# A change to a kernel

A Trainium2 kernel in raw Bass. Each change is traced through the code before it is run; then its result is given, and at the end why.

## The inputs

From the reference program:

~~~python
kernel_name = 'mk_gnn_preln_d1_gnn_r16_673c24'
~~~

The reference program's inputs, by name, type and shape:

~~~text
x: float32 [1024, 512]
src: int32 [16384]
dst: int32 [16384]
L0_gnn_cond: float32 [16, 256, 512]
L0_gnn_bn_w: float32 [512]
L0_gnn_bn_b: float32 [512]
L0_gnn_gcn_in_w: float32 [512, 512]
L0_gnn_gcn_in_b: float32 [512]
L0_gnn_gcn_out_w: float32 [512, 512]
L0_gnn_gcn_out_b: float32 [512]
L0_gnn_Wq: float32 [4, 512, 512]
L0_gnn_Wk: float32 [4, 512, 512]
L0_gnn_Wv: float32 [4, 512, 512]
L0_gnn_Wo: float32 [4, 512, 512]
L0_gnn_ln2_w: float32 [4, 512]
L0_gnn_ln2_b: float32 [4, 512]
L0_gnn_ln3_w: float32 [4, 512]
L0_gnn_ln3_b: float32 [4, 512]
L0_gnn_geglu_w: float32 [4, 512, 4096]
L0_gnn_geglu_b: float32 [4, 4096]
L0_gnn_ffo_w: float32 [4, 2048, 512]
L0_gnn_ffo_b: float32 [4, 512]
~~~

## The kernel

This version passes the check below. Parts that the changes do not touch are left out, as marked.

~~~python
import concourse.bass as bass
from concourse import mybir
from contextlib import ExitStack
def gnn_preln_kernel(
    nc: bass.Bass,
    x: bass.AP,
    src: bass.AP,
    dst: bass.AP,
    condT: bass.AP,
    pieces: bass.AP,
    cols: bass.AP,
    rows: bass.AP,
    out: bass.AP,
):
# ... lines 15 to 24 left out
    NT, KC = N // P, D // P
    GROUPS = condT.shape[0]
# ... lines 27 to 73 left out
    with ExitStack() as ctx:
# ... lines 75 to 128 left out
        (h,), (oh_s, oh_d, iota0, iota1, shift, minus, before, ones16, ind, ge, per_col, need_row) = overlay(
            [("h", [P, NT, D], f32)],
            [("oh_s", [P, RING, P], f16), ("oh_d", [P, RING, HALF], f16), ("iota0", [P, SLOTS + 1], f16),
             ("iota1", [P, HALF], f16), ("shift", [P, HALF], f16), ("minus", [P, P], f16),
             ("before", [P, P], f16), ("ones16", [P, P], f16), ("ind", [P, NT, P], f16),
             ("ge", [P, SLOTS], f16), ("per_col", [P, NT], f16), ("need_row", [P, P], f16)])
# ... lines 135 to 242 left out
        ps = ctx.enter_context(nc.psum_tensor("ps", [P, 8, 512], f32))
# ... lines 244 to 290 left out
        s_mm, mx_ok, exp_ok, rinv_ok, pn_ok = (sem("s_mm"), sem("mx_ok"), sem("exp_ok"), sem("rinv_ok"),
# ... lines 292 to 295 left out
        q_mm, q_ok, qb_hi_ok, qb_ok, qb_zero = (sem("q_mm"), sem("q_ok"),
                                                       sem("qb_hi_ok"), sem("qb_ok"), sem("qb_zero"))
        o_part_ok = sem("o_part_ok")
        o_hi_ok, o_ok, wo_mm, h_att, z3_ok, h_bias = (sem("o_hi_ok"), sem("o_ok"), sem("wo_mm"),
                                                      sem("h_att"), sem("z3_ok"), sem("h_bias"))
# ... lines 301 to 307 left out
        t_ok, t_hi_ok, t_lo_ok, x12_mm = sem("t_ok"), sem("t_hi_ok"), sem("t_lo_ok"), sem("x12_mm")
# ... lines 309 to 324 left out
        KEYS, VALUES = 0, 1
# ... lines 326 to 409 left out
        def _(sp):
# ... lines 411 to 453 left out
            def layer(l, first=False, last=False):
# ... lines 455 to 472 left out
                else:
                    for g in range(1, GROUPS):
                        load_blocks(g, range(BLOCKS), STEPS * kv_set(l, g - 1, VALUES))
# ... lines 476 to 533 left out
        def _(pool):
# ... lines 535 to 617 left out
            def cond_low(g, j):
                pool.wait_ge(c_hi, BLOCKS * g + j + 1)
                pool.tensor_tensor(cb[:, j, 1], cond_source(g, j), bits(cb[:, j, 0]), ALU.subtract).then_inc(c_lo, 1)
# ... lines 621 to 656 left out
            cond_low(0, 0)
            cond_sum(0, 3)
            cond_low(0, 1)
            first_rsqrt(0)
            pool.wait_ge(z2_ok, FIRST)
            for j in range(2, 5):
                cond_low(0, j)
            pool.wait_ge(x2_ok, FIRST)
            for j in range(5, BLOCKS):
                cond_low(0, j)
            for l in range(L):
                def f_low(q, s, half, c):
                    pool.wait_ge(f_hi_ok, 32 * l + 4 * q + s + 1)
                    pool.tensor_tensor(f_lo[q % 2][:, c, half * HALF:(half + 1) * HALF], ff[:, s % 2, :],
                                       bits(f_hi[q % 2][:, c, half * HALF:(half + 1) * HALF]),
                                       ALU.subtract).then_inc(f_ok, 1)
                def down_low(q):
                    r = DOWN_PIECE[q]
                    w_low(FIRST_PIECES + PIECES * l + r, r % 2, down_place(0, q), down_place(1, q))
                def ahead_low(q):
                    if l < L - 1:
                        attn_low(KEYS, q, l + 1)
                    else:
                        r = KEY_PIECE[q]
                        w_low(FIRST_PIECES + PIECES * l + r, r % 2, gcn_place(0, q), gcn_place(1, q))
                def up_low(r):
                    w_low(FIRST_PIECES + PIECES * l + r, r, up_place(0, r), up_place(1, r))
                def set_low(q, c):
                    r = set_piece(q, c)
                    hi, lo = set_place(0, c), set_place(1, c)
                    full_set = (q, c) == (1, 0)
                    if not full_set:
                        pool.wait_ge(s_ok, 4 * (short_set(l, q, c) + 1))
                    pool.wait_ge(a_hi_ok, SETS * l + 2 * (q - 1) + c + 1)
                    pool.tensor_tensor(lo[:, 0:3, :], stage[:, r % 2, 256:1024].rearrange("p (b n) -> p b n", n=256),
                                       bits(hi[:, 0:3, :]), ALU.subtract)
                    pool.wait_ge(w_hi_ok, FIRST_PIECES + PIECES * l + r + 1)
                    if full_set:
                        pool.tensor_tensor(lo[:, A21, :], stage[:, r % 2, 0:256], bits(hi[:, A21, :]),
                                           ALU.subtract).then_inc(w_ok, 1)
                    else:
                        pool.tensor_tensor(lo[:, 3:7, :], sums_s[:, :, :], bits(hi[:, 3:7, :]),
                                           ALU.subtract).then_inc(w_ok, 1)
                first_rsqrt(2 * l + 1)
                pool.wait_ge(z2_ok, 2 * FIRST * l + 2 * FIRST)
                if l == 0:
                    pool.wait_ge(agg_mm, NT)
                    pool.wait_ge(low_out, 32)
                kv_low(l, 0, KEYS, 0)
                zero_q()
                pool.wait_ge(x2_ok, 2 * FIRST * l + 2 * FIRST)
                for n in range(1, 3):
                    kv_low(l, 0, KEYS, n)
                attn_low(VALUES, 1, l)
                if l == 0:
                    for n in range(3):
                        cond_sum(1, n)
                def value_units(t):
                    g, last = t + 1, t == GROUPS - 1
                    if l == 0 and not last:
                        cond_low(g, 0)
                        cond_sum(g, 3)
                        cond_low(g, 1)
                    if last:
                        up_low(0)
                        up_low(1)
                    kv_low(l, t, VALUES, 0)
                    kv_low(l, t, VALUES, 1)
                    if l == 0 and not last:
                        cond_low(g, 2)
# ... lines 727 to 739 stand in the diff
                    if not last:
                        kv_low(l, t + 1, KEYS, 0)
                        kv_low(l, t + 1, KEYS, 1)
                    if t == 0:
                        wo_low(l, 1)
                    if not last:
                        kv_low(l, t + 1, KEYS, 2)
                    if l == 0 and t < GROUPS - 2:
                        for n in range(3):
                            cond_sum(g + 1, n)
                for t in range(GROUPS):
                    value_units(t)
# ... lines 752 to 764 stand in the diff
                        down_low(q)
                    f_low(q, 0, 1, 0)
                    f_low(q, 1, 0, 0)
                    if q == 1:
                        down_low(q)
                    if q + 1 < MG:
                        set_low(q + 1, 0)
                    f_low(q, 2, 1, 1)
                    f_low(q, 3, 0, 1)
                    if q + 1 < MG:
                        set_low(q + 1, 1)
                    if q in KEYS_IN:
                        ahead_low(KEYS_IN.index(q))
                wait_apart(pool, f_ok, 2 + 32 * l + 32)
                if l < L - 1:
                    attn_low(VALUES, 0, l + 1)
                    for half in range(2):
                        wq_low(l + 1, half)
                    first_rsqrt(2 * l + 2)
        @block.scalar
        def _(act):
            def w_high(n, slot, place):
                wait_apart(act, stage_in[slot], 8 * n + (16 if slot == 0 else 8))
                act.activation(place, stage[:, slot, :], ACT.Copy).then_inc(w_hi_ok, 1)
            def cond_high(g, j):
                if j == 0:
                    wait_apart(act, raw_in, 16 * g + 16)
                    if g:
                        wait_apart(act, cb_out, 16 * BLOCKS * g)
                if j in (1, 5, 6):
                    act.wait_ge(c_sum, 4 * g + {1: 2, 5: 3, 6: 4}[j])
                act.activation(cb[:, j, 0], cond_source(g, j), ACT.Copy).then_inc(c_hi, 1)
            def attn_high(kind, k, l):
                n = attn_piece(kind, k, l)
                hi = attn_place(0, kind, k)
                wait_apart(act, attn_in[n % 2], attn_count(kind, k, l))
                act.activation(hi[:, 0:3, :], stage[:, n % 2, 256:1024].rearrange("p (b n) -> p b n", n=256), ACT.Copy)
                act.wait_ge(wa_sum, 4 * attn_number(kind, k, l) + 4)
                act.activation(hi[:, 3:7, :], sums_s[:, :, :], ACT.Copy).then_inc(w_hi_ok, 1)
            def attn_first():
                wait_apart(act, attn_in[0], attn_count(KEYS, 0, 0))
                act.activation(attn_place(0, KEYS, 0)[:, 0:3, :],
                               stage[:, 0, 256:1024].rearrange("p (b n) -> p b n", n=256), ACT.Copy)
            def wq_high(l):
                wait_apart(act, whole_in, 64 * l + 32)
                for half in range(2):
                    k = slice(2 * half, 2 * half + 2)
                    raw = wq_raw if l else wq_first
                    act.activation(flat(wq_hi[:, k, :]), flat(raw[:, k, :]), ACT.Copy).then_inc(whole_hi_ok, 1)
            def wo_high(l, half):
                wait_apart(act, whole_in, 64 * l + 64)
                k = slice(2 * half, 2 * half + 2)
                act.activation(flat(wo_hi[:, k, :]), flat(wo_raw[:, k, :]), ACT.Copy).then_inc(whole_hi_ok, 1)
            def d_apart(first, end):
                for v in range(first, end):
                    last = act.activation(d_high[:, v, :], ends_i[:, 1, :], ACT.Sign, scale=2.0, bias=steps[:, v:v + 1])
                last.then_inc(d_apart_ok, 1)
            act.wait_ge(ends_in, 32)
            act.wait_ge(steps_ok, 1)
            d_apart(APART_BY_VECTOR, APART_BY_VECTOR + 8)
            act.wait_ge(open_mm, 1)
            act.activation(per_col[:, :], ps[:, 0, 0:NT], ACT.Copy).then_inc(open_ok, 1)
            act.activation(deg[:, :], ps[:, 0, 0:NT], ACT.Copy).then_inc(open_ok, 1)
            act.wait_ge(open_ok, 2)
# ... lines 829 to 968 left out
            for l in range(L):
# ... lines 970 to 988 left out
                def cond_block(t, j):
                    act.wait_ge(step_mm, STEPS * kv_set(0, t, VALUES) + j + 1)
# ... lines 991 to 1033 left out
                def exp_of(u):
# ... lines 1035 to 1038 left out
                    e.then_inc(exp_ok, 1)
# ... lines 1040 to 1049 left out
                def value_units(t):
# ... lines 1051 to 1053 left out
                    kv_first(t, VALUES)
# ... lines 1055 to 1063 left out
                    kv_11_high(t, VALUES)
# ... lines 1065 to 1069 left out
                    kv_high(t, VALUES, 0)
# ... lines 1071 to 1073 left out
                    kv_high(t, VALUES, 1)
# ... lines 1075 to 1077 left out
                    kv_high(t, VALUES, 2)
# ... lines 1079 to 1129 left out
                attn_high(VALUES, int(l > 0), l)
# ... lines 1131 to 1140 left out
                if l == 0:
                    attn_high(VALUES, 1, 0)
# ... lines 1143 to 1150 left out
                def gelu(s):
                    wait_apart(act, u_mm, 6 * l + s + 1)
                    act.activation(gel[:, s % 2, :], ps[:, step_bank(0, 0, s, 1), :], ACT.Gelu,
                                   bias=gate_bias(0, s % 2)).then_inc(gel_ok, 1)
                def down_high(q):
                    r = DOWN_PIECE[q]
                    piece_high(r, down_place(0, q))
                def ahead_high(q):
                    act.wait_ge(u_mm, 6 * l + 4)
                    if l < L - 1:
                        attn_high(KEYS, q, l + 1)
                    else:
                        piece_high(KEY_PIECE[q], gcn_place(0, q))
                def blocks_high(q, c):
                    r = set_piece(q, c)
                    wait_apart(act, set_in[c], 64 * ((MG - 1) * l + q))
                    if (q, c) == (2, 0):
                        act.wait_ge(u_mm, 6 * l + 6)
                    elif q > 1:
                        act.wait_ge(block_mm, 7 * (short_set(l, q - 1, c) + 1))
                    act.activation(set_place(0, c)[:, 0:3, :],
                                   stage[:, r % 2, 256:1024].rearrange("p (b n) -> p b n", n=256), ACT.Copy)\
                        .then_inc(a_hi_ok, 1)
                def a21_high():
                    act.activation(set_place(0, 0)[:, A21, :], stage[:, set_piece(1, 0) % 2, 0:256], ACT.Copy)\
                        .then_inc(w_hi_ok, 1)
                def sums_high(q, c):
                    act.wait_ge(s_ok, 4 * (short_set(l, q, c) + 1))
                    act.activation(set_place(0, c)[:, 3:7, :], sums_s[:, :, :], ACT.Copy).then_inc(w_hi_ok, 1)
                def t_high(n, part):
                    if (n, part) == (1, 0):
                        act.wait_ge(wo_mm, GROUPS * l + GROUPS)
                    act.wait_ge(t_ok, 8 * l + 4 * part + {1: 1, 3: 2, 2: 3}[n])
                    act.activation(t_split(0, n, T_TILES[part]), t_whole(n, T_TILES[part]), ACT.Copy).then_inc(t_hi_ok, 1)
                def t4_high():
                    act.wait_ge(t_ok, 8 * l + 8)
                    act.wait_ge(x12_mm, l + 1)
                    act.activation(t_split(0, 4, slice(0, 4)), t_whole(4, slice(0, 4)), ACT.Copy).then_inc(t_hi_ok, 1)
                def f_high(q, s, half, c):
                    act.wait_ge(ff_ok, 32 * l + 4 * q + s + 1)
                    if q == 1 and s == 0:
                        act.wait_ge(t_lo_ok, 7 * l + 7)
                    act.activation(f_hi[q % 2][:, c, half * HALF:(half + 1) * HALF], ff[:, s % 2, :], ACT.Copy)\
                        .then_inc(f_hi_ok, 1)
                def p1_copy(q, c):
                    n = short_set(l, q, c)
                    wait_apart(act, block_mm, 7 * n + 1)
                    act.activation(pre, ps[:, set_banks(q, c)[0], :], ACT.Copy).then_inc(p1_ok, 1)
                def set_gelu(q, c, e):
                    n = short_set(l, q, c)
                    wait_apart(act, sum_ok, 5 * n + (3, 5)[e])
                    act.activation(gel[:, e, :], gel[:, e, :], ACT.Gelu, bias=gate_bias(q, c)).then_inc(gel_ok, 1)
                def full_gelu(e):
                    x, y, z, v = set_banks(1, 0)
                    wait_apart(act, u_mm, 6 * l + 5 + e)
                    act.activation(gel[:, e, :], ps[:, (v, y)[e], :], ACT.Gelu, bias=gate_bias(1, 0)).then_inc(gel_ok, 1)
                gelu(0)
                x3_full(6)
                x3_high(6)
                down_high(0)
                gelu(1)
                blocks_high(1, 0)
                a21_high()
                x3_full(7)
                x3_high(7)
                t_high(1, 0)
                f_high(0, 0, 0, 0)
# ... lines 1218 to 1232 stand in the diff
                for q in range(1, MG):
                    if q > 1:
                        p1_copy(q, 0)
                        down_high(q)
                        set_gelu(q, 0, 0)
                    f_high(q, 0, 1, 0)
                    if q > 1:
                        set_gelu(q, 0, 1)
                        p1_copy(q, 1)
                    f_high(q, 1, 0, 0)
                    if q == 1:
                        down_high(q)
                    if q + 1 < MG:
                        blocks_high(q + 1, 0)
                    set_gelu(q, 1, 0)
                    if q + 1 < MG:
                        sums_high(q + 1, 0)
                    f_high(q, 2, 1, 1)
                    set_gelu(q, 1, 1)
                    f_high(q, 3, 0, 1)
                    if q + 1 < MG:
                        blocks_high(q + 1, 1)
                        sums_high(q + 1, 1)
                    if q in KEYS_IN:
                        ahead_high(KEYS_IN.index(q))
                wait_apart(act, block_mm, 7 * (short_set(l, MG - 1, 1) + 1))
                if l < L - 1:
                    attn_high(VALUES, 0, l + 1)
                    wq_high(l + 1)
            for t in TAIL_ORDER:
                act.wait_ge(h_ffo, 64 * L - NT + t + 1)
                act.activation(xs_hi[:, t, :], h[:, t, :], ACT.Identity, scale=dinv[:, t:t + 1]).then_inc(xs_hi_ok, 1)
            act.wait_ge(qb_zero, 2 * L + 2)
            for t in range(NT):
                act.wait_ge(x_in[t // (NT // 2)], 32)
                act.activation(z_end(t), x_end(t), ACT.Identity, scale=x_rstd[:, t:t + 1], bias=x_nm[:, t:t + 1])\
                    .then_inc(x_end_ok, 1)
            for n in range(NT):
                act.wait_ge(agg_mm, NT + n + 1)
                act.activation(yT_of(0, n), ps[:, n, :], ACT.Copy).then_inc(y_hi, 1)
        @block.vector
        def _(dve):
            dve.sem_inc(o_part_ok, 2)
            dve.sem_inc(h_att, 1)
            def norm_stats(k, parts):
                for n, part in enumerate(parts):
                    st = dve.bn_stats(stats[:, n, :], part)
                st.then_inc(ln, 1)
                dve.wait_ge(ln, 3 * k + 1)
                dve.bn_aggr(mv[:, :], stats[:, 0:len(parts), :].rearrange("p a s -> p (a s)"))\
                    .then_inc(ln, 1)
                dve.wait_ge(ln, 3 * k + 2)
                dve.tensor_scalar(veps[:, :], mv[:, 1:2], EPS, None, ALU.add).then_inc(ln, 1)
            def norm_wait(k):
                dve.wait_ge(rs, k + 1)
            def norm(k, parts):
                norm_stats(k, parts)
                norm_wait(k)
            dve.wait_ge(iota_ok, 3)
            dve.tensor_scalar(before[:, :], iota1[:, 0:P], index[:, 0:1], None, ALU.is_gt).then_inc(before_ok, 1)
            dve.tensor_scalar(later[:, :], iota1[:, 0:P], index[:, 0:1], None, ALU.is_gt).then_inc(before_ok, 1)
            dve.wait_ge(ends_in, 32)
            dve.tensor_scalar(blk_i, ends_i[:, 0, :], 7, None, ALU.logical_shift_right).then_inc(ends_ok, 1)
            dve.tensor_scalar(low_i[:, :], ends_i[:, 0, :], P - 1, None, ALU.bitwise_and).then_inc(ends_ok, 1)
# ... lines 1297 to 1605 left out
            for l in range(L):
# ... lines 1607 to 1640 left out
                def value_low():
                    n = attn_piece(VALUES, 0, 0)
                    hi, lo = attn_place(0, VALUES, 0), attn_place(1, VALUES, 0)
# ... lines 1644 to 1657 left out
                def o_part(u, p):
                    dve.wait_ge(pv_mm, u + 1)
                    if p == 0 and u:
                        dve.wait_ge(o_ok, u // PAIRS)
# ... lines 1662 to 1667 left out
                def o_low(g):
                    dve.wait_ge(o_hi_ok, g + 1)
                    dve.tensor_tensor(oT_lo[:, :, :], o_full[:, :, :], bits(oT_hi[:, :, :]), ALU.subtract)\
                        .then_inc(o_ok, 1)
# ... lines 1672 to 1675 left out
                def softmax(u):
                    dve.wait_ge(exp_ok, u + 1)
# ... lines 1678 to 1692 left out
                def z3_of(g, k):
                    norm_wait(k)
                    dve.tensor_scalar(z3[:, g, :], h[:, g, :], mv[:, 0:1], rstd[:, 0:1],
                                      ALU.subtract, ALU.mult).then_inc(z3_ok, 1)
                def add_bias(g):
                    dve.wait_ge(z3_ok, GROUPS * l + g + 1)
# ... lines 1699 to 1705 left out
                def value_units(t):
                    u = UNITS * l + PAIRS * t
                    softmax(u)
                    kv_two(t, VALUES)
# ... lines 1710 to 1716 left out
                    kv_five(t, VALUES)
                    if t and ahead:
                        q_low(t, 1)
                    kv_11_low(t, VALUES)
                    maxima(u + 1)
                    pT_low(u)
                    kv_late(t, VALUES, 0)
                    if t == 0:
                        kv_late(t, VALUES, 1)
# ... lines 1726 to 1728 left out
                    if t:
                        kv_late(t, VALUES, 1)
# ... lines 1731 to 1733 left out
                    kv_late(t, VALUES, 2)
# ... lines 1735 to 1792 left out
                attn_sums(VALUES, int(l > 0), l)
# ... lines 1794 to 1804 left out
                if l == 0:
                    attn_sums(VALUES, 1, 0)
# ... lines 1807 to 1815 left out
                def mlp_step(s):
                    n = 32 * l + s
                    dve.wait_ge(f_ok, n + 1)
                    dve.wait_ge(gel_ok, n + 1)
                    dve.scalar_tensor_tensor(ff[:, s % 2, :], ps[:, step_bank(0, 0, s, 0), :], value_bias(0, s % 2),
                                             gel[:, s % 2, :], ALU.add, ALU.mult).then_inc(ff_ok, 1)
# ... lines 1822 to 1829 left out
                def t_low(n, part):
                    wait_apart(dve, t_hi_ok, 7 * l + 3 * part + {1: 1, 3: 2, 2: 3}[n])
                    dve.tensor_tensor(t_split(1, n, T_TILES[part]), t_whole(n, T_TILES[part]),
                                      bits(t_split(0, n, T_TILES[part])), ALU.subtract).then_inc(t_lo_ok, 1)
                def t4_low():
                    wait_apart(dve, t_hi_ok, 7 * l + 7)
                    dve.tensor_tensor(t_split(1, 4, slice(0, 4)), t_whole(4, slice(0, 4)),
                                      bits(t_split(0, 4, slice(0, 4))), ALU.subtract).then_inc(t_lo_ok, 1)
                def weight_sums(q, c):
                    r, n = set_piece(q, c), short_set(l, q, c)
                    a21, a11, a12, a22 = (stage[:, r % 2, 256 * m:256 * m + 256] for m in range(4))
                    s1, s2, s3, s4 = (sums_s[:, m, :] for m in range(4))
                    before_it = set_piece(q, 0) if c else set_piece(q - 1, 1)
                    if c == 0 and q - 2 in KEYS_IN:
                        before_it = KEY_PIECE[KEYS_IN.index(q - 2)]
                    wait_apart(dve, set_in[c], 64 * ((MG - 1) * l + q))
                    dve.wait_ge(w_ok, FIRST_PIECES + PIECES * l + before_it + 1)
                    dve.tensor_tensor(s1, a21, a22, ALU.add).then_inc(s_ok, 1)
                    dve.tensor_tensor(s3, a11, a21, ALU.subtract).then_inc(s_ok, 1)
                    dve.wait_ge(s_ok, 4 * n + 1)
                    dve.tensor_tensor(s2, s1, a11, ALU.subtract).then_inc(s_ok, 1)
                    dve.wait_ge(s_ok, 4 * n + 3)
                    dve.tensor_tensor(s4, a12, s2, ALU.subtract).then_inc(s_ok, 1)
                def set_first(q, c):
                    n = short_set(l, q, c)
                    x, y, z, v = set_banks(q, c)
                    wait_apart(dve, block_mm, 7 * n + 2)
                    dve.wait_ge(p1_ok, n + 1)
                    dve.tensor_tensor(pre, ps[:, y, :], pre, ALU.add).then_inc(sum_ok, 1)
                    dve.wait_ge(block_mm, 7 * n + 3)
                    dve.wait_ge(sum_ok, 5 * n + 1)
                    dve.tensor_tensor(pre_5, ps[:, z, :], pre, ALU.add).then_inc(sum_ok, 1)
                    dve.wait_ge(block_mm, 7 * n + 4)
                    dve.wait_ge(sum_ok, 5 * n + 2)
                    dve.tensor_tensor(gel[:, 0, :], ps[:, v, :], pre_5, ALU.add).then_inc(sum_ok, 1)
                def set_last(q, c):
                    n, e = short_set(l, q, c), 32 * l + 4 * q + 2 * c
                    x, y, z, v = set_banks(q, c)
                    wait_apart(dve, block_mm, 7 * n + 6)
                    dve.scalar_tensor_tensor(ps[:, z, :], ps[:, z, :], value_bias(q, c), pre, ALU.add, ALU.add)\
                        .then_inc(sum_ok, 1)
                    dve.wait_ge(f_ok, e + 1)
                    dve.wait_ge(gel_ok, e + 1)
                    dve.wait_ge(sum_ok, 5 * n + 4)
                    dve.tensor_tensor(ff[:, 0, :], ps[:, z, :], gel[:, 0, :], ALU.mult).then_inc(ff_ok, 1)
                    dve.wait_ge(block_mm, 7 * n + 7)
                    dve.tensor_tensor(gel[:, 1, :], ps[:, v, :], pre, ALU.add).then_inc(sum_ok, 1)
                    dve.wait_ge(f_ok, e + 2)
                    dve.wait_ge(gel_ok, e + 2)
                    dve.scalar_tensor_tensor(ff[:, 1, :], ps[:, x, :], value_bias(q, c), gel[:, 1, :],
                                             ALU.add, ALU.mult).then_inc(ff_ok, 1)
                def full_set(e):
                    x, y, z, v = set_banks(1, 0)
                    n = 32 * l + 4 + e
                    dve.wait_ge(f_ok, n + 1)
                    dve.wait_ge(gel_ok, n + 1)
                    dve.scalar_tensor_tensor(ff[:, e, :], ps[:, (z, x)[e], :], value_bias(1, 0), gel[:, e, :],
                                             ALU.add, ALU.mult).then_inc(ff_ok, 1)
                def add_down(q, tiles):
                    for t in tiles:
                        dve.wait_ge(ffo_mm, 64 * l + 8 * q + t + 1)
                        dve.tensor_tensor(h[:, t, :], h[:, t, :], ps[:, down_bank(q, t), :], ALU.add)\
                            .then_inc(h_ffo, 1)
                        if l == L - 1 or q < MG - 1:
                            continue
                        if 1 <= t <= FIRST:
                            wait_apart(dve, h_ffo, 64 * l + 64 - NT + t)
                            first_stats_of(2 * l + 2, t - 1)
                        if t == FIRST:
                            first_aggregates(2 * l + 2)
                        if t >= NT - 2:
                            first_z2(2 * l + 2, range(2) if t == NT - 2 else range(2, FIRST))
                add_bias(NT - 2)
                mlp_step(0)
                residual(NT - 1, GROUPS * l + NT - 1)
                x3_low(NT - 2)
                z3_of(NT - 1, GROUPS * l + NT - 1)
                mlp_step(1)
                t_sums(0, (1,))
                t_sums(0, (3,))
                x3_low(NT - 1)
                t_low(1, 0)
# ... lines 1912 to 1922 stand in the diff
                for e in range(2):
                    full_set(e)
                add_bias(NT - 1)
                for q in range(1, MG):
                    if q > 1:
                        set_first(q, 0)
                        set_last(q, 0)
                    set_first(q, 1)
                    if q + 1 < MG:
                        weight_sums(q + 1, 0)
                    set_last(q, 1)
                    add_down(q - 1, range(3))
                    if q + 1 < MG:
                        weight_sums(q + 1, 1)
                    elif l < L - 1:
                        attn_sums(VALUES, 0, l + 1)
                    add_down(q - 1, range(3, NT))
                    if q in KEYS_IN and l < L - 1:
                        attn_sums(KEYS, KEYS_IN.index(q), l + 1)
                add_down(MG - 1, range(NT))
                wait_apart(dve, h_ffo, 64 * l + 64)
            gcn_end()
        @block.tensor
        def _(pe):
            def product(bank, steps, first=True, last=True):
                n = len(steps)
                for i, (l_hi, l_lo, r_hi, r_lo) in enumerate(steps):
                    pe.matmul(bank, l_hi, r_hi, start=(first and i == 0), stop=False)
                    pe.matmul(bank, l_hi, r_lo, start=False, stop=False)
                    end = pe.matmul(bank, l_lo, r_hi, start=False, stop=(last and i == n - 1))
                return end
            pe.wait_ge(const_ok, 4)
            pe.wait_ge(ind_ok, 1)
            for b in range(NT):
                last = pe.matmul(ps[:, 0, b:b + 1], ind[:, b, :], ones16[:, 0:1], start=True, stop=True)
            last.then_inc(open_mm, 1)
            def x_transpose(t):
                pe.wait_ge(x0_ok, t + 1)
                if t >= 4:
                    pe.wait_ge(x0T_ok, t - 3)
                for k in range(KC):
                    last = pe.transpose(ps[:, 4 + t % 4, k * P:(k + 1) * P], z1[:, t, k * P:(k + 1) * P], ident[:, :])
                last.then_inc(x0_mm, 1)
            pe.wait_ge(open_ok, 2)
            pe.matmul(ps[0:NT, 1, 0:1], per_col[:, :], ones16[:, 0:1], start=True, stop=True).then_inc(open_mm, 1)
            pe.wait_ge(before_ok, 1)
            pe.wait_ge(centre_ok, 1)
            for half in range(2):
                part = slice(4 * half, 4 * half + 4)
                pe.matmul(ps[:, 2 + half, :], ones16[0:1, :], centre[0:1, 0:1].broadcast_to([1, HALF]), start=True, stop=False)
                pe.matmul(ps[:, 2 + half, :], before[:, :], ind[:, part, :].rearrange("p b n -> p (b n)"),
                          start=False, stop=False)
            pe.wait_ge(open_ok, 3)
            for half in range(2):
                part = slice(4 * half, 4 * half + 4)
                pe.matmul(ps[:, 2 + half, :], ones16[:, :], upto[:, part, :].rearrange("p b n -> p (b n)"),
                          start=False, stop=False)
            pe.wait_ge(open_ok, 6)
            for half in range(2):
                part = slice(4 * half, 4 * half + 4)
                last = pe.matmul(ps[:, 2 + half, :], need_row[0:NT, :],
                                 before[0:NT, part].unsqueeze(2).broadcast_to([NT, 4, P]), start=False, stop=True)
            last.then_inc(open_mm, 1)
            pe.matmul(ps[0:NT, 1, 2 * NT:2 * NT + 1], before[0:NT, 0:NT], need_row[0:NT, 0:1], start=True, stop=True)\
# ... lines 1987 to 2137 left out
            for l in range(L):
                def kv_step(t, kind, j):
                    n = kv_set(l, t, kind)
                    if kind == KEYS and l == 0:
                        pe.wait_ge(c_lo, BLOCKS * t + j + 1)
                    elif kind == KEYS and j in (0, 4):
                        pe.wait_ge(cb_in[j // 4], (64, 48)[j // 4] * (GROUPS * (l - 1) + t + 1))
                    if j == 0 and n:
                        pe.wait_ge(kv_11, n)
                    elif j == 1 and n:
                        pe.wait_ge(kv_sum, 5 * n)
                    elif j == 3:
                        pe.wait_ge(kv_p1, n + 1)
                    elif j == 4:
                        pe.wait_ge(kv_sum, 5 * n + 2)
                    elif j == 6:
                        pe.wait_ge(kv_sum, 5 * n + 4)
                    bank = (A_BANK, B_BANK, C_BANK, A_BANK, C_BANK, B_BANK, B_BANK)[j]
                    fresh, w = j in (0, 1, 2, 5), STEP_WEIGHTS[j]
                    for i in range(2):
                        to = ps[:, bank, 256 * i:256 * i + 256]
                        for k in range(2):
                            if kind == KEYS:
                                r = slice(i * P, (i + 1) * P)
                                l_hi, l_lo = wk_hi[:, k, w, r], wk_lo[:, k, w, r]
                                r_hi, r_lo = cb[:, j, 0, k, :], cb[:, j, 1, k, :]
                            else:
                                r = slice(i * P, (i + 1) * P)
                                l_hi, l_lo = cb[:, j, 0, k, r], cb[:, j, 1, k, r]
                                r_hi, r_lo = wv_hi[:, k, w, :], wv_lo[:, k, w, :]
                            pe.matmul(to, l_hi, r_hi, start=(fresh and i == 0 and k == 0), stop=False,
                                      skip_group_check=True)
                            pe.matmul(to, l_hi, r_lo, start=False, stop=False, skip_group_check=True)
                            last = pe.matmul(to, l_lo, r_hi, start=False, stop=(k == 1), skip_group_check=True)
                    last.then_inc(step_mm, 1)
                def s_product(u, t, p):
                    n = kv_set(l, t, KEYS)
                    if p < 2:
                        pe.wait_ge(kv_11, n + 1)
                        pe.wait_ge(kv_ok, 3 * n + 1)
                    else:
                        pe.wait_ge(kv_ok, 3 * n + 3)
                    pe.wait_ge(qb_ok, kv_set(l, t, p // 2) + 1)
                    for b in range(2):
                        r = slice(b * M, (b + 1) * M)
                        last = product(ps[:, S_BANK, r], [(qbd(0, t, p)[:, p % 2, b, :], qbd(1, t, p)[:, p % 2, b, :],
                                                           kT_hi[:, p, r], kT_lo[:, p, r])])
                    last.then_inc(s_mm, 1)
# ... lines 2186 to 2195 left out
                def pv_product(u, t, p):
                    n = kv_set(l, t, VALUES)
# ... lines 2198 to 2246 left out
                def wo_product(g):
                    pe.wait_ge(o_ok, g + 1)
# ... lines 2249 to 2252 left out
                def t3(t):
                    pe.wait_ge(z3_ok, NT * l + t + 1)
# ... lines 2255 to 2266 left out
                def mlp_step(j, a, s):
                    pe.wait_ge(ff_ok, 32 * l + 8 * j + 4 * a + s - 1)
                    mlp_product(j, a, s, 0)
                    mlp_product(j, a, s, 1).then_inc(u_mm, 1)
# ... lines 2271 to 2278 left out
                        last = pe.matmul(ps[:, bank, :], lo[:, a, r], moving[0][:, n, :], start=False, stop=(n == 1),
                                         skip_group_check=True)
                    return last
                def block_product(bank, a, c, moving, first=True):
                    block_steps(bank, a, c, moving, first).then_inc(block_mm, 1)
                def moving_t(n):
                    return t_place(0, n), t_place(1, n)
                def moving_x(n):
                    row, col = {11: (0, 0), 12: (0, 1), 21: (1, 0), 22: (1, 1)}[n]
                    return xT3_hi[col][:, 2 * row:2 * row + 2, :], xT3_lo[col][:, 2 * row:2 * row + 2, :]
                def full_product():
                    x, y, z, v = set_banks(1, 0)
                    pe.wait_ge(w_ok, FIRST_PIECES + PIECES * l + set_piece(1, 0) + 1)
                    block_steps(z, A11, 0, moving_x(12))
                    block_steps(v, A21, 0, moving_x(12)).then_inc(x12_mm, 1)
                    block_steps(z, A12, 0, moving_x(22), first=False)
                    block_steps(v, A22, 0, moving_x(22), first=False).then_inc(u_mm, 1)
                    block_steps(x, A11, 0, moving_x(11))
                    block_steps(y, A21, 0, moving_x(11))
                    block_steps(x, A12, 0, moving_x(21), first=False)
                    block_steps(y, A22, 0, moving_x(21), first=False).then_inc(u_mm, 1)
                def set_product(q, c):
                    n = short_set(l, q, c)
                    x, y, z, v = set_banks(q, c)
                    def bank_free(i):
                        if q > 1 and c == 0:
                            pe.wait_ge(h_ffo, 64 * l + 8 * (q - 2) + 5 + i)
                    pe.wait_ge(w_ok, FIRST_PIECES + PIECES * l + set_piece(q, c) + 1)
                    if q == 1:
                        pe.wait_ge(ff_ok, 32 * l + 4)
                    elif (q, c) == (2, 0):
                        pe.wait_ge(ff_ok, 32 * l + 8)
                    bank_free(0)
                    block_product(x, A11, c, moving_x(11))
                    if q == 1:
                        pe.wait_ge(t_lo_ok, 7 * l + 6)
                    bank_free(1)
                    block_product(y, S2, c, moving_t(2))
                    bank_free(2)
                    block_product(z, S1, c, moving_t(1))
                    bank_free(3)
                    block_product(v, S3, c, moving_t(3))
                    pe.wait_ge(p1_ok, n + 1)
                    block_product(x, A12, c, moving_x(21), first=False)
                    pe.wait_ge(sum_ok, 5 * n + 2)
                    block_product(z, S4, c, moving_x(22), first=False)
                    pe.wait_ge(sum_ok, 5 * n + 3)
                    if q == 1:
                        pe.wait_ge(t_lo_ok, 7 * l + 7)
                    block_product(v, A22, c, moving_t(4), first=False)
                def value_units(t):
                    u, last = UNITS * l + PAIRS * t, t == GROUPS - 1
                    kv_step(t, VALUES, 0)
                    kv_step(t, VALUES, 1)
                    if t:
                        pv_product(u - 2, t - 1, 2)
                    kv_step(t, VALUES, 2)
                    kv_step(t, VALUES, 3)
                    if t > 1:
                        t3(t - 2)
                    p_transpose(u)
                    s_product(u + 1, t, 1)
                    kv_step(t, VALUES, 4)
                    kv_step(t, VALUES, 5)
                    if t:
# ... lines 2344 to 2353 stand in the diff
                        kv_step(t + 1, KEYS, 0)
                        kv_step(t + 1, KEYS, 1)
                    pv_product(u - 2, t, 0)
                    if last:
                        pe.wait_ge(kv_sum, 5 * (kv_set(l, t, VALUES) + 1))
                        pe.wait_ge(w_ok, FIRST_PIECES + PIECES * l + 2)
                        pe.wait_ge(x3_ok, 2 + NT * l + 2)
                        mlp_product(0, 0, 0, 1, slice(0, 2 * P))
                    if t:
                        wo_product(GROUPS * l + t - 1)
                    if not last:
                        kv_step(t + 1, KEYS, 2)
                        kv_step(t + 1, KEYS, 3)
                    p_transpose(u)
                    s_product(u + 1, t, 3)
                    if not last:
                        kv_step(t + 1, KEYS, 4)
                        kv_step(t + 1, KEYS, 5)
                    else:
                        pe.wait_ge(full3_ok, NT * l + 6)
                        mlp_product(0, 0, 0, 0, slice(0, 2 * P))
                    pv_product(u - 1, t, 1)
                    if not last:
                        kv_step(t + 1, KEYS, 6)
                    else:
                        mlp_product(0, 0, 1, 0, slice(0, 2 * P))
                        pv_product(u, t, 2)
                    p_transpose(u + 1)
                    if not last:
                        s_product(u + 2, t + 1, 0)
                    else:
                        mlp_product(0, 0, 1, 1, slice(0, 2 * P))
                        pe.wait_ge(x3_ok, 2 + NT * l + 4)
                        mlp_product(0, 0, 0, 1, slice(2 * P, HALF))
                        pv_product(u + 1, t, 3)
                pe.wait_ge(w_ok, attn_piece(KEYS, 1, l) + 1)
                for j in range(2):
                    kv_step(0, KEYS, j)
                first_t2(0)
                for j in range(2, 5):
                    kv_step(0, KEYS, j)
                for p in range(3):
                    q_product(0, p)
                first_t2(1, T2_ORDER[1][:3])
                q_product(0, 3)
                first_t2(1, T2_ORDER[1][3:])
                kv_step(0, KEYS, 5)
                q_product(1, 0, range(1))
                kv_step(0, KEYS, 6)
                q_product(1, 0, range(1, KC))
                for p in range(1, PAIRS):
                    q_product(1, p)
                s_product(UNITS * l, 0, 0)
                pe.wait_ge(w_ok, attn_piece(VALUES, 1, l) + 1)
                for t in range(GROUPS):
                    value_units(t)
                    key_units(t)
                def down_product(q):
                    pe.wait_ge(w_ok, FIRST_PIECES + PIECES * l + DOWN_PIECE[q] + 1)
                    pe.wait_ge(f_ok, 2 + 32 * l + 4 * q + 4)
                    if q < MG - 1:
                        pe.wait_ge(ff_ok, 32 * l + 4 * q + 6)
                    for t in range(NT):
                        if q == MG - 1 and t < 4:
                            pe.wait_ge(h_ffo, 64 * l + 8 * q - 3 + t)
# ... lines 2419 to 2538 left out
~~~

## The check

Each version is built for the chip and then run in the instruction-level simulator with its race detector on. The run must end, and the outputs must be finite and agree with the reference within bounds. A version can fail by a data race, a semaphore race, a deadlock, NaN or inf, wrong values, a read of memory that it has not written, or a refusal by the build. The simulator fills memory that was never written with NaN and refuses most reads of bytes that still belong to an earlier tile.

## Change 1, to the kernel above

~~~diff
--- before.py
+++ after.py
@@ -727,13 +727,15 @@
                         cond_low(g, 3)
                 def key_units(t):
                     g, last = t + 1, t == GROUPS - 1
+                    if last:
+                        pool.wait_ge(o_ok, GROUPS * l + t)
                     kv_low(l, t, VALUES, 2)
                     if l == 0 and not last:
                         cond_low(g, 4)
+                        cond_low(g, 5)
                     if t and not last:
                         rsqrt(GROUPS * l + t - 1)
                     if l == 0 and not last:
-                        cond_low(g, 5)
                         cond_low(g, 6)
                     if t == 0:
                         wo_low(l, 0)
@@ -752,13 +754,15 @@
                     key_units(t)
                 for t in (NT - 2, NT - 1):
                     rsqrt(GROUPS * l + t)
+                pool.wait_ge(z3_ok, NT * l + NT)
+                down_low(0)
                 wait_apart(pool, x3_ok, 2 + NT * l + NT)
-                down_low(0)
                 set_low(1, 0)
                 f_low(0, 0, 0, 0)
                 f_low(0, 1, 0, 1)
+                set_low(1, 1)
+                pool.wait_ge(t_lo_ok, 7 * l + 6)
                 f_low(0, 2, 1, 0)
-                set_low(1, 1)
                 f_low(0, 3, 1, 1)
                 for q in range(1, MG):
                     if q > 1:
@@ -1218,15 +1222,15 @@
                 t_high(3, 0)
                 t_high(2, 0)
                 f_high(0, 1, 0, 1)
+                blocks_high(1, 1)
                 for n in (1, 3, 2):
                     t_high(n, 1)
                 gelu(2)
+                gelu(3)
+                sums_high(1, 1)
+                t4_high()
                 f_high(0, 2, 1, 0)
-                gelu(3)
-                blocks_high(1, 1)
-                sums_high(1, 1)
                 f_high(0, 3, 1, 1)
-                t4_high()
                 full_gelu(0)
                 full_gelu(1)
                 p1_copy(1, 1)
@@ -1912,11 +1916,11 @@
                 t_sums(0, (2,))
                 t_sums(0, (4,))
                 t_sums(1, (1, 3, 2, 4))
+                weight_sums(1, 1)
+                mlp_step(2)
+                mlp_step(3)
                 t_low(3, 0)
                 t_low(2, 0)
-                mlp_step(2)
-                weight_sums(1, 1)
-                mlp_step(3)
                 for n in (1, 3, 2):
                     t_low(n, 1)
                 t4_low()
@@ -2344,10 +2348,11 @@
                         pv_product(u - 1, t - 1, 3)
                         kv_step(t, VALUES, 6)
                         p_transpose(u + 1)
+                        s_product(u + 2, t, 2)
                     else:
+                        s_product(u + 2, t, 2)
+                        kv_step(t, VALUES, 6)
                         p_transpose(u + 1)
-                        kv_step(t, VALUES, 6)
-                    s_product(u + 2, t, 2)
                 def key_units(t):
                     u, last = UNITS * l + PAIRS * t + 2, t == GROUPS - 1
                     if not last:
~~~

### Trace

1. Hunks in the diff's order.
- Pool `key_units`: a new wait on `o_ok` when `last`; `cond_low(g, 5)` moves ahead of `rsqrt`.
- Pool MLP start: a new wait on `z3_ok`; `down_low(0)` moves ahead of the `x3_ok` wait; `set_low(1, 1)` moves ahead of `f_low(0, 2, ...)`; a new wait on `t_lo_ok`.
- ACT: `blocks_high(1, 1)`, `gelu(3)`, `sums_high(1, 1)` and `t4_high` move ahead of `f_high(0, 2, ...)`.
- DVE: `weight_sums(1, 1)` and `mlp_step(2)`, `mlp_step(3)` move ahead of `t_low(3, 0)`, `t_low(2, 0)`.
- PE `value_units`: for t = 0, `s_product(u + 2, t, 2)` goes ahead of `kv_step(t, VALUES, 6)` and `p_transpose(u + 1)`. It touches `ps[:, S_BANK, :]`.

2. Does `pool.wait_ge(o_ok, GROUPS * l + t)` close a cycle? `o_low(g)` raises the count to g + 1, so at t = GROUPS - 1 the wait asks for the previous group. Its last product, `pv_product(u - 1, t - 1, 3)`, is issued in PE `value_units(t)`, ahead of any use of this `kv_low`. The DVE call place of `o_low` is left out; no printed line makes it depend on this Pool step.

3. `cond_low(g, 5)` needs `c_hi` at BLOCKS*g + 6, whose ACT step waits `c_sum` 4g + 3. `cond_sum(g, 2)` ran in the previous `key_units`, or before the loop for g = 1. The ACT call order is left out; nothing printed makes it need this `rsqrt`.

4. Pool `z3_ok` at NT*l + NT: DVE reaches `z3_of(NT - 1)` after `mlp_step(0)`, which asks `f_ok` 32l + 1. Elsewhere the full count is `2 + 32 * l + 32`, so two credits exist and no `f_low` is needed. `rs` comes from the Pool `rsqrt` just before. No cycle. The region of `down_place(1, 0)` is left out.

5. Does the MLP reorder hang? Take l = 0.
- DVE `weight_sums(1, 1)` waits on `w_ok` of `set_piece(1, 0)`; Pool's `set_low(1, 0)` needs ACT `blocks_high(1, 0)` and `a21_high`, both earlier.
- `mlp_step(2)` wants `f_ok` 3 and `mlp_step(3)` wants 4: `f_low(0, 0)` and `f_low(0, 1)`, which precede `set_low(1, 1)`.
- `gelu(3)` needs `u_mm` 4; PE asks `ff_ok` 2 for it, so `gel[:, 1]` has been read.
- `sums_high(1, 1)` follows `weight_sums`, which has no wait on it.
- Pool's `t_lo_ok` 6 needs the six `t_low`, whose `t_high` partners all precede `gelu(2)`.

This part runs on. Counters `w_ok`, `f_ok`, `t_hi_ok`, `t_lo_ok` and `w_hi_ok` keep their order of increments.

6. `t4_high` now precedes `f_high(0, 2, ...)` and waits for `x12_mm`. If PE put `down_product(0)` before `full_product`, this would hang; the call place is left out. `add_down(0)` comes after `set_last(1, 1)` on DVE, which suggests the safe order.

7. `f_high(0, 2)` used to follow `ff_ok` 3, which DVE gave after `t_low(2, 0)`; now it gives it before. Whether `f_hi[0]` shares bytes with a `t_whole` is left out, so this stays open.

8. Now PE at t = 0, u = UNITS*l. `s_product(u + 1, 0, 1)` fills `ps[:, S_BANK, r]` for b = 0, 1. The slice has no index by u, so there is one score buffer. Then come `kv_step` 4 and 5, and at once `s_product(u + 2, 0, 2)` into the same columns, with `start=True`. What says the scores of u + 1 have been read? Its printed waits are `kv_ok` 3n + 3 for the keys of t = 0 and `qb_ok` at `kv_set(l, 0, 1) + 1`; neither names `mx_ok`, `exp_ok` or `pn_ok`.

9. Could `kv_step` 4 close it? It waits `kv_sum` 5n + 2, and DVE runs `kv_two(t, VALUES)` and `kv_five(t, VALUES)` before `maxima(u + 1)`. So that count can arrive before the maxima, hence before `exp_of(u + 1)`. In every other printed place `p_transpose` of a unit precedes the next unit's `s_product`; the transpose needs the probabilities, which come after exp. At t = 0 that order is removed.

10. Could `qb_ok` close it? It does if the query split for pairs 2 and 3 follows `softmax(u + 1)`. For later t, `q_low(t, 1)` stands before `maxima(u + 1)`; the t = 0 place is left out. No printed line gives the order. The Trainium skill's PSUM page says the chip does not arbitrate a TensorE write against another engine's access to one bank and quadrant.

11. Weighing: the MLP moves keep their counts, and the unseen regions in steps 4 and 7 are lesser doubts. The likeliest fault is PE overwriting `S_BANK` while DVE's maxima or ACT's exp of unit u + 1 are still due, met in layer 0 at t = 0. The forecast is a data race; a pass would need `qb_ok` to order the reads.

Verdict before the run: it fails with a data race (chance of passing: 33 in 100).

### Result

The version failed with a data race.

~~~text
PsumBankConflict: PSUM bank conflict (core 0): PE WRITE(ps) and the earlier DVE READ(ps) both use PSUM bank 3, partitions 0-31, and nothing orders them: the earlier instruction is DVE instruction #534 and engine PE is only synchronized with DVE instructions through #532.
Prior Instruction I-8537 : DVE TensorReduce wait:S[s_mm]>=2 out=[dt.float32@nmx_set:[[2, 128], [1, 2]]] in=[dt.float32@ps_set+1536:[[4096, 128], [256, 2], [1, 256]]] op=AluOpType.max axis=AxisListType.X negate=True  update:S[mx_ok]++1
Current Instruction I-17066 :  PE Matmult wait:S[qb_ok]>=2 out=[dt.float32@ps_set+1536:[[4096, 128], [1, 256]]] in=[dt.float32r@kT_hi_set+1024:[[2048, 128], [1, 256]], dt.float32r@qbd23_set:[[1024, 128], [1, 128]]] start_tensor_calc=True stop_tensor_calc=False tile_size=(128, 128) tile_position=(0, 0) 
~~~

## Trying a fix

Steps 8 to 10 found it: PE's `Matmult`, released by `qb_ok` 2, is `s_product(u + 2, t, 2)`; the unfinished `TensorReduce` on bank 3, DVE #534, gives `mx_ok` for unit 1. `p_transpose(u + 1)` comes first; `kv_step(t, VALUES, 6)` can stay early.

~~~diff
--- before.py
+++ after.py
@@ -2351,7 +2351,7 @@
                         s_product(u + 2, t, 2)
                     else:
-                        s_product(u + 2, t, 2)
                         kv_step(t, VALUES, 6)
                         p_transpose(u + 1)
+                        s_product(u + 2, t, 2)
                 def key_units(t):
                     u, last = UNITS * l + PAIRS * t + 2, t == GROUPS - 1
~~~

The transpose of unit u + 1 needs its probabilities, so its maxima and exp have read the scores before the next product writes bank 3. The t = 0 branch then has the order that the t > 0 branch already uses, which makes a hang unlikely. The count of every semaphore stays. The remaining risk lies in the MLP moves of steps 4, 6 and 7, whose memory places and PE call order are left out and which the first fault may have hidden. Chance of passing: 66 in 100.

The patched version passed the check.

The run confirms that the order kv_step 6, `p_transpose(u + 1)`, `s_product(u + 2, t, 2)` closes the fault and that no second one shows; the patched version was not run on a chip. It is a cure. Steps 8 to 10 do not call the reduction "unfinished", nor does the message: "nothing orders them". That the transpose needs the probabilities rests on its left-out body. The early score product is given up; `p_transpose`, `s_product`, `kv_step` might keep it ahead of `kv_step(t, VALUES, 6)` (not run).

## Why change 1 failed

The rule comes from the message and the PSUM page of the Trainium skill: two engines' accesses to one bank and quadrant need an order between them. The page measured a TensorE write against a VectorE read there as an error with wrong data. A chip would likely raise that error when the two overlap (not run).

Before the change, `p_transpose(u + 1)` stood first; likely it waits on probabilities that depend on the exp and the maxima.

The trace in hindsight. The forecast before the first run was right, and by the true cause. Steps 8 and 9 decided it. Step 10's doubt over `qb_ok` is settled: that wait did not cover the reduction.

Steps 2 to 7, 9 and 10 rested on left-out lines, step 5 for the left-out PE calls of `mlp_product`, step 9 for where `kv_sum` rises and for the body of `p_transpose`. The patched version keeps the moves of steps 2 to 7, so the simulator found no hang or race there; a chip was not run.

To carry over. When a matmul into a single-buffered PSUM bank is moved ahead of an instruction that consumes the previous result, find a wait, direct or through a chain of waits, that still orders every earlier reader of that bank before the write.
